# A change to a kernel

A Trainium2 kernel in raw Bass. Each change is traced through the code before it is run; then its result is given, and at the end why.

## The kernel

This version passes the check below. Parts that the changes do not touch are left out, as marked.

~~~python
# ... lines 1 to 3 stand in the diff
from concourse import mybir
F32 = mybir.dt.float32
I32 = mybir.dt.int32
ALU = mybir.AluOpType
ACT = mybir.ActivationFunctionType
AX = mybir.AxisListType
P = 128
SLOTS = 4
GROUP = P * SLOTS
WINDOW = 128
WIDE = 256
# ... lines 15 to 21 stand in the diff
def wait_apart(engine, semaphore, count, waited):
    engine.wait_ge(semaphore, count)
    engine.sem_inc(waited, 1)
def build(nc, x, src, src_tail, dst, dst_tail, weight, weight_tail, attr, w0, b0, w1, b1, w2, b2, out):
    N, D = x.shape
    E = attr.shape[0]
    HID = b1.shape[0] * b1.shape[1]
    HALVES = HID // P
    assert D == P and HALVES == 2
    FULL = E // GROUP
    TAIL = (E - FULL * GROUP) // SLOTS
    NG = FULL + 1
    TURNS = FULL // RING
# ... lines 35 to 47 stand in the diff
    with ctx:
        def sbuf(name, shape, dtype=F32):
            return ctx.enter_context(nc.sbuf_tensor(name, shape, dtype))
        def psum(name, shape):
            return ctx.enter_context(nc.psum_tensor(name, shape, F32))
        def sem(name):
            return ctx.enter_context(nc.semaphore(name))
        sums = sbuf("sums", [P, 2, SUMS])
        src_sb = sbuf("src_sb", [P, NG * SLOTS], I32)
        dst_i = sbuf("dst_i", [P, NG * SLOTS], I32)
        dst_f = sbuf("dst_f", [P, NG * SLOTS])
        local = sbuf("local", [P, NG * SLOTS])
        weight_sb = sbuf("weight_sb", [P, NG * SLOTS])
        attr_sb = sbuf("attr_sb", [P, PAIRS, 2, SLOTS, D])
        rows = sbuf("rows", [P, RING, SLOTS, D])
        staged = sbuf("staged", [P, RING, SLOTS], I32)
        onehot = sbuf("onehot", [P, 2, 2, SLOTS, WINDOW])
        wide_onehot = onehot[:, :, :, :, :].rearrange("p a k s w -> p (a k s w)").rearrange(
# ... lines 66 to 72 stand in the diff
        w0_sb = sbuf("w0_sb", [P, D])
        b0_sb = sbuf("b0_sb", [P, 1])
        w1_sb = sbuf("w1_sb", [P, 2, HID])
        b1_sb = sbuf("b1_sb", [P, HALVES])
        w2_sb = sbuf("w2_sb", [P, HALVES, D])
        b2_sb = sbuf("b2_sb", [1, D])
        ends = sbuf("ends", [P, 2, NG])
# ... lines 80 to 89 stand in the diff
        turns_i = sbuf("turns_i", [1, TURNS + 1, 2], I32)
# ... lines 91 to 113 stand in the diff
        params_loaded = sem("params_loaded")
        attr_loaded = [sem(f"attr_loaded{i}") for i in range(PAIRS)]
        gathered = [sem(f"gathered{i}") for i in range(RING)]
# ... lines 117 to 127 left out
        tables_ready = sem("tables_ready")
        staged_ready = sem("staged_ready")
        onehot_ready = sem("onehot_ready")
# ... lines 131 to 137 stand in the diff
        wide_step = sem("wide_step")
        wide_ready = sem("wide_ready")
# ... lines 140 to 151 stand in the diff
        h_ready = sem("h_ready")
        hT_ready = sem("hT_ready")
        y_ready = sem("y_ready")
        x2_ready = sem("x2_ready")
        x2_stored = sem("x2_stored")
        pool_waited = sem("pool_waited")
        dve_waited = sem("dve_waited")
        pe_waited = sem("pe_waited")
        act_waited = sem("act_waited")
        src_v = src_sb[:, :].rearrange("p (g s) -> p g s", s=SLOTS)
        dst_v = dst_f[:, :].rearrange("p (g s) -> p g s", s=SLOTS)
        local_v = local[:, :].rearrange("p (g s) -> p g s", s=SLOTS)
        attr_pairs = attr[0:FULL * GROUP, :].rearrange("(q a p s) d -> q p a (s d)", a=2, p=P, s=SLOTS)
# ... lines 165 to 190 stand in the diff
            sp.dma_start(weight_sb[0:TAIL, MAIN:], weight_tail).then_inc(weight_loaded, 16)
            def load_attr(q, slot):
                sp.dma_start(attr_sb[:, slot, :, :, :].rearrange("p a s d -> p a (s d)"),
                             attr_pairs[bass.ds(q, 1), :, :, :].rearrange("q p a n -> (q p) a n")
# ... lines 195 to 221 stand in the diff
            wide = sp.value_load(wide_i[0:1, 0:1], min_val=0, max_val=1)
            with sp.If(wide > 0):
                sp.wait_ge(group_summed, NG)
                with sp.Fori(0, FULL) as g:
                    sp.wait_ge(wide_summed, g * WINDOWS)
                    sp.dma_start(attr_sb[:, 0, 0, :, :].rearrange("p s d -> p (s d)"),
                                 attr_groups[bass.ds(g, 1), :, :].rearrange("g p n -> (g p) n")
                                 ).then_inc(wide_attr_loaded, 16)
                sp.wait_ge(wide_summed, FULL * WINDOWS)
# ... lines 231 to 237 stand in the diff
            pool.memset(ident[:, :], 0.0).then_inc(consts_zeroed, 1)
            pool.memset(ones[:, :], 1.0).then_inc(consts_ready, 1)
            pool.memset(eps[:, :], EPS).then_inc(consts_ready, 1)
            pool.iota(iota_i[:, :], pattern=[[1, WIDE]], base=0, channel_multiplier=0).then_inc(consts_ready, 1)
            pool.wait_ge(consts_zeroed, 1)
            pool.affine_select(out=ident[:, :], in_=ident[:, :], compare_op=ALU.not_equal, fill=1.0, base=0,
                               pattern=[[-1, P]], channel_multiplier=1).then_inc(consts_ready, 1)
            def gather(slot, n, semaphore):
                for s in range(SLOTS):
# ... lines 247 to 257 stand in the diff
            with pool.If(wide > 0):
                with pool.Fori(0, FULL) as g:
                    wait_apart(pool, wide_staged, g + 1, pool_waited)
                    gather(0, P, wide_gathered)
                pool.wait_ge(wide_staged, NG)
                gather(0, TAIL, wide_gathered)
        @block.vector
        def _(dve):
            steps = [0]
            def step(instruction):
                steps[0] += 1
                instruction.then_inc(setup_step, 1)
                dve.wait_ge(setup_step, steps[0])
            def stage(g, slot, n=P):
# ... lines 272 to 284 stand in the diff
            nc.vector.memset(ends[:, 1, FULL:NG], -3e4)
            step(nc.vector.tensor_copy(dst_f[0:TAIL, MAIN:], dst_i[0:TAIL, MAIN:]))
            for k, op in enumerate((ALU.min, ALU.max)):
                nc.vector.tensor_reduce(ends[:, k, 0:FULL], dst_v[:, 0:FULL, :], axis=AX.X, op=op)
                nc.vector.tensor_reduce(ends[0:TAIL, k, FULL:NG], dst_v[0:TAIL, FULL:NG, :], axis=AX.X,
# ... lines 290 to 293 left out
            for k, op in enumerate((ALU.min, ALU.max)):
                dve.wait_ge(ends_transposed, k + 1)
                view = ends_ps[:, :].rearrange("p (c e) -> p c e", e=P)
                if CH > 1:
                    nc.vector.tensor_reduce(ends_t[:, k, 0:last], view[:, 0:last, :], axis=AX.X, op=op)
                step(nc.vector.tensor_reduce(ends_t[0:LASTCH, k, last:CH], view[0:LASTCH, last:CH, :],
                                             axis=AX.X, op=op))
                for c in range(CH):
                    n = P if c < last else LASTCH
                    ins = nc.vector.tensor_scalar(diag[0:n, k, c, :], ident[0:n, :], ends_t[0:n, k, c:c + 1], None,
# ... lines 304 to 330 stand in the diff
            step(nc.vector.tensor_copy(ready[0:1, 1:TURNS], blocks_i))
            step(nc.vector.tensor_scalar(ready[0:1, 1:TURNS], ready[0:1, 1:TURNS], any_wide[0:1, 2:3],
                                         float(UNITS - 1), ALU.mult, ALU.min))
            step(nc.vector.memset(ready[0:1, 0:1], 0.0))
# ... lines 335 to 394 stand in the diff
                    min_val=0, max_val=N - 1)[1]
                for k in range(RING):
                    g = t * RING + k
                    if isinstance(g, int) and g + 1 == FULL:
                        make_onehots(FULL, 0, TAIL)
# ... lines 400 to 419 stand in the diff
                with dve.If(go > 0):
                    turn(t, u)
                with dve.Else():
                    turn(t, None)
            go, u = unit_of(dve, TURNS - 1)
            with dve.If(go > 0):
# ... lines 426 to 434 stand in the diff
                    ends_at = (local[0:n, lo:hi], dst_f[0:n, lo:hi])
                    step(nc.vector.tensor_scalar(ends_at[0], ends_at[0], float(WINDOW), None, ALU.is_ge))
                    step(nc.vector.tensor_scalar(ends_at[1], ends_at[1], 1.0, None, ALU.add))
                    step(nc.vector.tensor_tensor(ends_at[1], ends_at[1], ends_at[0], ALU.mult))
                    step(nc.vector.tensor_scalar(ends_at[1], ends_at[1], -1.0, None, ALU.add))
                def wide_group(g, n):
                    wait(dve, wide_summed, g * WINDOWS)
# ... lines 442 to 445 left out
                    with dve.Fori(0, WINDOWS) as v:
                        turn = g * WINDOWS + v
                        dve.wait_ge(wide_step, turn + g + 1)
                        for s in range(SLOTS):
                            at = relative[0:n, s:s + 1]
                            nc.vector.tensor_scalar(wide_onehot[0:n, s, 1, :], iota[0:n, :], at, None, ALU.is_equal)
                            ins = nc.vector.tensor_scalar(wide_onehot[0:n, s, 0, :], iota[0:n, :], at,
                                                          weight_sb[0:n, bass.ds(g * SLOTS + s, 1)],
                                                          ALU.is_equal, ALU.mult)
                        ins.then_inc(wide_ready, 1)
# ... lines 456 to 459 left out
                        at = sums[:, :, bass.ds(v * WIDE, WIDE)]
                        nc.vector.tensor_tensor(at, at, group_ps[0][:, :, :], ALU.add).then_inc(wide_added, 1)
                        dve.wait_ge(wide_added, turn + 1)
# ... lines 463 to 480 stand in the diff
                wait_apart(act, onehot_ready, g + 1, act_waited)
                for s in range(SLOTS):
# ... lines 483 to 510 stand in the diff
                    if isinstance(g, int) and g + 1 == FULL:
                        weigh(FULL, 0, TAIL)
                    else:
                        weigh(g + 1, (k + 1) % 2)
# ... lines 515 to 530 stand in the diff
            act.wait_ge(tables_ready, 1)
            with act.Fori(1, TURNS - 1) as t:
                go, u = unit_of(act, t)
                with act.If(go > 0):
# ... lines 535 to 537 left out
            go, u = unit_of(act, TURNS - 1)
            with act.If(go > 0):
# ... lines 540 to 555 stand in the diff
            pe.wait_ge(consts_ready, 4)
            for k in range(2):
                pe.wait_ge(ends_ready, k + 1)
                wait(pe, ends_reduced, k)
                for c in range(CH):
                    n = P if c < last else LASTCH
# ... lines 562 to 568 stand in the diff
                    ins = nc.tensor.matmul(to[:, c * P:c * P + n], ones[0:n, :], diag[0:n, k, c, 0:n],
                                           start=True, stop=True)
                ins.then_inc(ends_spread, 1)
            def product(slot, kind, data, n=P):
                for s in range(SLOTS):
# ... lines 574 to 611 stand in the diff
                    pe.wait_ge(onehot_ready, g + 1)
                    if k % 2 == 0:
                        pe.wait_ge(attr_loaded[k // 2], 16 * t + 16)
# ... lines 615 to 627 stand in the diff
            turn(0, None)
            pe.wait_ge(tables_ready, 1)
            pe.wait_ge(params_loaded, 16 * 6)
            with pe.Fori(1, TURNS) as t:
# ... lines 632 to 636 left out
            pe.wait_ge(sums_added, FULL - 1)
            pe.wait_ge(onehot_ready, NG)
            pe.wait_ge(attr_loaded[0], 16 * (TURNS + 1))
            product(0, 1, attr_sb[:, 0, 0, :, :], TAIL)
            pe.wait_ge(weighted_ready, NG)
            pe.wait_ge(gathered[0], 16 * SLOTS * (TURNS + 1))
            product(0, 0, rows[:, 0, :, :], TAIL).then_inc(group_summed, 1)
            wide = pe.value_load(wide_i[0:1, 0:1], min_val=0, max_val=1)
            with pe.If(wide > 0):
                def wide_group(g, n):
                    pe.wait_ge(wide_attr_loaded, 16 * g + 16)
                    wait_apart(pe, wide_gathered, 16 * SLOTS * g + 16 * SLOTS, pe_waited)
                    with pe.Fori(0, WINDOWS) as v:
                        pe.wait_ge(wide_ready, g * WINDOWS + v + 1)
                        pe.wait_ge(wide_added, g * WINDOWS + v)
                        for kind, data in ((1, attr_sb[0:n, 0, 0, :, :]), (0, rows[0:n, 0, :, :])):
                            for s in range(SLOTS):
                                ins = nc.tensor.matmul(group_ps[0][:, kind, :], data[:, s, :],
                                                       wide_onehot[0:n, s, kind, :],
                                                       start=(s == 0), stop=(s == SLOTS - 1))
                        ins.then_inc(wide_summed, 1)
# ... lines 658 to 673 stand in the diff
        whole = a[:full * GROUP].reshape(full, P, SLOTS).transpose(1, 0, 2).reshape(P, full * SLOTS)
        return whole, a[full * GROUP:].reshape(-1, SLOTS)
    named = {"x": x}
    for name, a in (("src", src), ("dst", dst), ("weight", edge_weight)):
# ... lines 678 to 700 left out
~~~

## The check

Each version is built for the chip and then run in the instruction-level simulator with its race detector on. The run must end, and the outputs must be finite and agree with the reference within bounds. A version can fail by a data race, a semaphore race, a deadlock, NaN or inf, wrong values, a read of memory that it has not written, or a refusal by the build. The simulator fills memory that was never written with NaN and refuses most reads of bytes that still belong to an earlier tile.

## Change 1, to the kernel above

~~~diff
--- before.py
+++ after.py
@@ -1,3 +1,4 @@
+from collections import namedtuple
 from contextlib import ExitStack
 import numpy as np
 import concourse.bass as bass
@@ -15,7 +16,9 @@
 RING = 6
 PAIRS = RING // 2
 UNIT = 3
+ZEROES = 384
 EPS = 1e-5
+Part = namedtuple("Part", "before first sizes at bank")
 def wait(engine, semaphore, count):
     if not isinstance(count, int) or count > 0:
         engine.wait_ge(semaphore, count)
@@ -35,13 +38,15 @@
     assert FULL % RING == 0 and 0 < TAIL < P and TAIL * SLOTS + FULL * GROUP == E and NG <= 512
     SPAN = UNIT * P
     UNITS = N // SPAN
-    LAST = N - UNITS * SPAN
-    assert 0 < LAST < SPAN
-    WHOLE = [P] * UNIT
-    REST = [P] * (LAST // P) + [LAST % P] * (LAST % P > 0)
+    FIRST_LAST = (UNITS - 1) * SPAN
+    LAST_SIZES = [min(P, N - n) for n in range(FIRST_LAST, N, P)]
+    LAST = len(LAST_SIZES)
+    LASTS = [Part(UNITS - 1 + i, FIRST_LAST + i * P, [n], i, i % 2) for i, n in enumerate(LAST_SIZES)]
+    assert N > UNITS * SPAN and LAST_SIZES[-1] < P
     WINDOWS = -(-N // WIDE)
     SUMS = max(WINDOWS * WIDE, N - 1 + WINDOW)
     SUMS += SUMS % 2
+    ACT_ZEROES = SUMS // 4
     CH = -(-NG // P)
     LASTCH = NG - (CH - 1) * P
     ctx = ExitStack()
@@ -66,7 +71,7 @@
             "p (s k w) -> p s k w", s=SLOTS, k=2)
         ident = sbuf("ident", [P, P])
         ones = sbuf("ones", [P, P])
-        zero = sbuf("zero", [P, 512])
+        zero = sbuf("zero", [P, ZEROES])
         eps = sbuf("eps", [P, 1])
         iota_i = sbuf("iota_i", [P, WIDE], I32)
         iota = sbuf("iota", [P, WIDE])
@@ -80,10 +85,10 @@
         ends_t = sbuf("ends_t", [P, 2, CH])
         diag = sbuf("diag", [P, 2, CH, P])
         base_f = sbuf("base_f", [P, NG])
-        span = sbuf("span", [P, NG])
+        span = ends[:, 0, :]
         any_wide = sbuf("any_wide", [P, 3])
         wide_i = sbuf("wide_i", [1, 1], I32)
-        later = sbuf("later", [1, 2, NG])
+        later = sbuf("later", [1, 2, TURNS])
         ready_i = sbuf("ready_i", [1, TURNS], I32)
         ready = sbuf("ready", [1, TURNS])
         done = sbuf("done", [1, TURNS + 1])
@@ -91,23 +96,25 @@
         base_i = sbuf("base_i", [1, TURNS + 1, RING], I32)
         relative = sbuf("relative", [P, SLOTS])
         x_sb = sbuf("x_sb", [P, UNIT, D])
-        r0T = sbuf("r0T", [P, SPAN])
-        s1 = sbuf("s1", [P, UNIT, D])
-        x1 = sbuf("x1", [P, UNIT, D])
-        x1T = sbuf("x1T", [P, SPAN])
-        hT = sbuf("hT", [P, HALVES, SPAN])
-        s2 = sbuf("s2", [P, UNIT, D])
-        x2 = sbuf("x2", [P, UNIT, D])
-        stats = sbuf("stats", [P, 2, UNIT, 6])
-        moments = sbuf("moments", [P, 2, UNIT, 2])
-        deviation = sbuf("deviation", [P, 2, 2, UNIT])
+        x_last = sbuf("x_last", [P, LAST, D])
+        r0T = sbuf("r0T", [P, LAST * P])
+        s1 = sbuf("s1", [P, LAST, D])
+        x1 = sbuf("x1", [P, LAST, D])
+        x1T = sbuf("x1T", [P, LAST * P])
+        hT = sbuf("hT", [P, HALVES, LAST * P])
+        s2 = sbuf("s2", [P, LAST, D])
+        x2 = sbuf("x2", [P, LAST, D])
+        stats = sbuf("stats", [P, 2, LAST, 6])
+        moments = sbuf("moments", [P, 2, LAST, 2])
+        deviation = sbuf("deviation", [P, 2, 2, LAST])
         group_ps = [psum(f"group_ps{i}", [P, 2, WIDE]) for i in range(2)]
-        z0_ps = psum("z0_ps", [P, 512])
-        r0_ps = psum("r0_ps", [P, 512])
+        z0_ps = [psum("z0_ps", [P, 512]), group_ps[0][:, :, :].rearrange("p a b -> p (a b)")]
+        r0_ps = [psum("r0_ps", [P, 512]), group_ps[1][:, :, :].rearrange("p a b -> p (a b)")]
         x1T_ps = psum("x1T_ps", [P, 512])
         h_ps = [psum(f"h_ps{k}", [P, 512]) for k in range(HALVES)]
         y_ps = psum("y_ps", [P, 512])
         ends_ps = y_ps
+        first_staged = sem("first_staged")
         src_loaded = sem("src_loaded")
         dst_loaded = sem("dst_loaded")
         weight_loaded = sem("weight_loaded")
@@ -131,7 +138,6 @@
         weighted_ready = sem("weighted_ready")
         group_summed = sem("group_summed")
         sums_added = sem("sums_added")
-        sums_final = sem("sums_final")
         wide_attr_loaded = sem("wide_attr_loaded")
         wide_staged = sem("wide_staged")
         wide_gathered = sem("wide_gathered")
@@ -140,12 +146,13 @@
         wide_summed = sem("wide_summed")
         wide_added = sem("wide_added")
         x_loaded = sem("x_loaded")
+        x_last_loaded = sem("x_last_loaded")
         z0_ready = sem("z0_ready")
         r0T_ready = sem("r0T_ready")
         r0_ready = sem("r0_ready")
-        norm_step = sem("norm_step")
-        moments_ready = sem("moments_ready")
-        deviation_ready = sem("deviation_ready")
+        norm_step = [sem(f"norm_step{i}") for i in range(2)]
+        moments_ready = [sem(f"moments_ready{i}") for i in range(2)]
+        deviation_ready = [sem(f"deviation_ready{i}") for i in range(2)]
         x1_ready = sem("x1_ready")
         x1T_ready = sem("x1T_ready")
         x1T_copied = sem("x1T_copied")
@@ -165,26 +172,25 @@
         attr_groups = attr[0:FULL * GROUP, :].rearrange("(g p s) d -> g p (s d)", p=P, s=SLOTS)
         attr_tail = attr[FULL * GROUP:E, :].rearrange("(p s) d -> p (s d)", s=SLOTS)
         MAIN = FULL * SLOTS
-        def by_block(ps):
-            return ps[:, 0:SPAN].rearrange("p (c d) -> p c d", d=P)
+        def by_block(ps, part):
+            return ps[:, 0:len(part.sizes) * P].rearrange("p (c d) -> p c d", d=P)
+        def unit(u):
+            return Part(u, u * SPAN, [P] * UNIT, 0, 0)
         def unit_of(engine, t):
             go, u = nc.values_load_multi_w_load_instructions(
                 turns_i[0:1, bass.ds(t, 1), :].rearrange("a b c -> a (b c)"), engines=[engine.engine],
                 min_val=0, max_val=UNITS - 1)[1]
             return go, u
-        def spans(sizes):
-            full = sum(n == P for n in sizes)
-            return [(P, 0, full)] * (full > 0) + [(sizes[-1], full, full + 1)] * (full < len(sizes))
         def remaining(engine, body):
             first = unit_of(engine, TURNS)[1]
-            with engine.Fori(first, UNITS) as u:
-                body(u, WHOLE)
-            body(UNITS, REST)
+            with engine.If(first < UNITS - 1):
+                with engine.Fori(first, UNITS - 1) as u:
+                    body(unit(u))
         block = ctx.enter_context(nc.Block())
         @block.sync
         def _(sp):
-            sp.dma_start(src_sb[:, 0:MAIN], src).then_inc(src_loaded, 16)
-            sp.dma_start(src_sb[0:TAIL, MAIN:], src_tail).then_inc(src_loaded, 16)
+            sp.dma_start(staged[:, :, :].rearrange("p k s -> p (k s)"), src[:, 0:RING * SLOTS]
+                         ).then_inc(first_staged, 16)
             sp.dma_start(dst_i[:, 0:MAIN], dst).then_inc(dst_loaded, 16)
             sp.dma_start(dst_i[0:TAIL, MAIN:], dst_tail).then_inc(dst_loaded, 16)
             sp.dma_start(weight_sb[:, 0:MAIN], weight).then_inc(weight_loaded, 16)
@@ -195,27 +201,31 @@
                              if not isinstance(q, int) else attr_pairs[q]).then_inc(attr_loaded[slot], 16)
             for j in range(PAIRS):
                 load_attr(j, j)
+            sp.dma_start(src_sb[:, 0:MAIN], src).then_inc(src_loaded, 16)
+            sp.dma_start(src_sb[0:TAIL, MAIN:], src_tail).then_inc(src_loaded, 16)
             for sb, dram in ((w0_sb[:, :], w0), (b0_sb[:, :], b0), (w1_sb[:, :, :], w1), (b1_sb[:, :], b1),
                              (w2_sb[:, :, :], w2), (b2_sb[:, :], b2)):
                 sp.dma_start(sb, dram).then_inc(params_loaded, 16)
-            def load_x(u, sizes):
-                wait(sp, x1_ready, u)
-                for k, (n, lo, hi) in enumerate(spans(sizes)):
-                    sp.dma_start(x_sb[0:n, lo:hi, :],
-                                 x[bass.ds(u * SPAN + lo * P, n * (hi - lo)), :].rearrange(
-                                     "(c p) d -> p c d", p=n)).then_inc(x_loaded, 16)
+            sp.dma_start(x_last[:, 0:LAST - 1, :], x[FIRST_LAST:FIRST_LAST + (LAST - 1) * P, :].rearrange(
+                "(c p) d -> p c d", p=P)).then_inc(x_last_loaded, 16)
+            sp.dma_start(x_last[0:LAST_SIZES[-1], LAST - 1, :], x[FIRST_LAST + (LAST - 1) * P:N, :]
+                         ).then_inc(x_last_loaded, 16)
+            def load_x(part):
+                sp.wait_ge(x1_ready, part.before)
+                sp.dma_start(x_sb[:, :, :], x[bass.ds(part.first, SPAN), :].rearrange("(c p) d -> p c d", p=P)
+                             ).then_inc(x_loaded, 16)
             sp.wait_ge(tables_ready, 1)
             with sp.Fori(0, TURNS - 1) as t:
                 go, u = unit_of(sp, t)
                 with sp.If(go > 0):
-                    load_x(u, WHOLE)
+                    load_x(unit(u))
                 for j in range(PAIRS):
                     q = t * PAIRS + j
                     sp.wait_ge(group_summed, 2 * q + 2)
                     load_attr(q + PAIRS, j)
             go, u = unit_of(sp, TURNS - 1)
             with sp.If(go > 0):
-                load_x(u, WHOLE)
+                load_x(unit(u))
             sp.wait_ge(group_summed, FULL - RING + 2)
             sp.dma_start(attr_sb[0:TAIL, 0, 0, :, :].rearrange("p s d -> p (s d)"), attr_tail
                          ).then_inc(attr_loaded[0], 16)
@@ -231,7 +241,11 @@
                 sp.dma_start(attr_sb[0:TAIL, 0, 0, :, :].rearrange("p s d -> p (s d)"),
                              attr_tail).then_inc(wide_attr_loaded, 16)
             remaining(sp, load_x)
-            sp.wait_ge(x2_stored, 16 * (UNITS + len(spans(REST))))
+            for part in LASTS:
+                sp.wait_ge(x2_ready, part.before + 1)
+                n = part.sizes[0]
+                sp.dma_start(out[part.first:part.first + n, :], x2[0:n, part.at, :]).then_inc(x2_stored, 16)
+            sp.wait_ge(x2_stored, 16 * (UNITS - 1 + LAST))
         @block.gpsimd
         def _(pool):
             pool.memset(zero[:, :], 0.0).then_inc(zero_ready, 1)
@@ -247,11 +261,14 @@
                     pool.indirect_dma_start(rows[0:n, slot, s, :], None, x,
                                             bass.IndirectOffsetOnAxis(ap=staged[0:n, slot, s:s + 1], axis=0)
                                             ).then_inc(semaphore, 16)
-            with pool.Fori(0, TURNS) as t:
+            pool.wait_ge(first_staged, 16)
+            for k in range(RING):
+                gather(k, P, gathered[k])
+            with pool.Fori(1, TURNS) as t:
                 for k in range(RING):
-                    wait_apart(pool, staged_ready, t * RING + k + 1, pool_waited)
+                    wait_apart(pool, staged_ready, (t - 1) * RING + k + 1, pool_waited)
                     gather(k, P, gathered[k])
-            pool.wait_ge(staged_ready, NG)
+            pool.wait_ge(staged_ready, NG - RING)
             gather(0, TAIL, gathered[0])
             pool.wait_ge(tables_ready, 1)
             wide = pool.value_load(wide_i[0:1, 0:1], min_val=0, max_val=1)
@@ -272,13 +289,16 @@
                 nc.vector.tensor_copy(staged[0:n, slot, :], src_sb[0:n, bass.ds(g * SLOTS, SLOTS)]
                                       ).then_inc(staged_ready, 1)
             dve.wait_ge(zero_ready, 1)
-            for lo in range(0, SUMS, 512):
-                hi = min(lo + 512, SUMS)
+            for lo in range(ACT_ZEROES, SUMS, ZEROES):
+                hi = min(lo + ZEROES, SUMS)
                 ins = nc.vector.tensor_copy(sums[:, 1, lo:hi], zero[:, 0:hi - lo])
             ins.then_inc(sums_zeroed, 1)
-            dve.wait_ge(src_loaded, 32)
-            for k in range(RING):
-                stage(k, k)
+            def make_onehots(g, slot, n=P):
+                wait(dve, group_summed, g - 1)
+                at = local[0:n, bass.ds(g * SLOTS, SLOTS)].unsqueeze(2).to_broadcast([n, SLOTS, WINDOW])
+                nc.vector.tensor_tensor(onehot[0:n, slot, 1, :, :],
+                                        iota[0:n, 0:WINDOW].unsqueeze(1).to_broadcast([n, SLOTS, WINDOW]), at,
+                                        ALU.is_equal).then_inc(onehot_ready, 1)
             dve.wait_ge(dst_loaded, 32)
             nc.vector.tensor_copy(dst_f[:, 0:MAIN], dst_i[:, 0:MAIN])
             nc.vector.memset(ends[:, 0, FULL:NG], 3e4)
@@ -304,27 +324,34 @@
                                                   ALU.mult)
                 ins.then_inc(ends_reduced, 1)
             dve.wait_ge(ends_spread, 1)
-            step(nc.vector.tensor_copy(base_f[:, :], z0_ps[:, 0:NG]))
-            for n, lo, hi in ((P, 0, FULL), (TAIL, FULL, NG)):
-                nc.vector.tensor_tensor(local_v[0:n, lo:hi, :], dst_v[0:n, lo:hi, :],
-                                        base_f[0:n, lo:hi].unsqueeze(2).to_broadcast([n, hi - lo, SLOTS]),
-                                        ALU.subtract)
+            step(nc.vector.tensor_copy(base_f[:, :], z0_ps[0][:, 0:NG]))
             nc.vector.tensor_copy(base_i[0:1, :, :].rearrange("a t k -> a (t k)")[:, 0:NG], base_f[0:1, :])
+            for n, lo, hi in ((TAIL, FULL, NG), (P, 0, FULL)):
+                ins = nc.vector.tensor_tensor(local_v[0:n, lo:hi, :], dst_v[0:n, lo:hi, :],
+                                              base_f[0:n, lo:hi].unsqueeze(2).to_broadcast([n, hi - lo, SLOTS]),
+                                              ALU.subtract)
+            step(ins)
+            make_onehots(0, 0)
             dve.wait_ge(ends_spread, 2)
-            step(nc.vector.tensor_tensor(span[:, :], r0_ps[:, 0:NG], base_f[:, :], ALU.subtract))
-            step(nc.vector.tensor_reduce(any_wide[:, 0:1], span[:, :], axis=AX.X, op=ALU.max))
+            step(nc.vector.tensor_tensor(span, r0_ps[0][:, 0:NG], base_f[:, :], ALU.subtract))
+            step(nc.vector.tensor_reduce(any_wide[:, 0:1], span, axis=AX.X, op=ALU.max))
             step(nc.vector.tensor_scalar(any_wide[:, 1:2], any_wide[:, 0:1], float(WINDOW), None, ALU.is_ge))
             nc.vector.tensor_copy(wide_i[0:1, :], any_wide[0:1, 1:2])
             step(nc.vector.tensor_scalar(any_wide[:, 2:3], any_wide[:, 1:2], -1.0, 1.0, ALU.mult, ALU.add))
-            step(nc.vector.tensor_copy(later[0:1, 0, :], base_f[0:1, :]))
+            rest_of = NG - (RING * TURNS - 1)
+            nc.vector.tensor_reduce(later[0:1, 0, 0:TURNS - 1],
+                                    base_f[0:1, RING - 1:RING * TURNS - 1].rearrange("a (t k) -> a t k", k=RING),
+                                    axis=AX.X, op=ALU.min)
+            step(nc.vector.tensor_reduce(later[0:1, 0, TURNS - 1:TURNS], base_f[0:1, NG - rest_of:NG], axis=AX.X,
+                                         op=ALU.min))
             reach, k = 1, 0
-            while reach < NG:
-                nc.vector.tensor_copy(later[0:1, 1 - k, NG - reach:NG], later[0:1, k, NG - reach:NG])
-                step(nc.vector.tensor_tensor(later[0:1, 1 - k, 0:NG - reach], later[0:1, k, 0:NG - reach],
-                                             later[0:1, k, reach:NG], ALU.min))
+            while reach < TURNS:
+                nc.vector.tensor_copy(later[0:1, 1 - k, TURNS - reach:TURNS], later[0:1, k, TURNS - reach:TURNS])
+                step(nc.vector.tensor_tensor(later[0:1, 1 - k, 0:TURNS - reach], later[0:1, k, 0:TURNS - reach],
+                                             later[0:1, k, reach:TURNS], ALU.min))
                 reach, k = 2 * reach, 1 - k
             blocks_i = ready_i[0:1, 1:TURNS]
-            step(nc.vector.tensor_copy(blocks_i, later[0:1, k, RING - 1:RING * (TURNS - 1):RING]))
+            step(nc.vector.tensor_copy(blocks_i, later[0:1, k, 0:TURNS - 1]))
             step(nc.vector.tensor_single_scalar(blocks_i, blocks_i, P.bit_length() - 1, ALU.arith_shift_right))
             step(nc.vector.tensor_scalar(blocks_i, blocks_i, float((1 << 16) // UNIT + 1), None, ALU.mult))
             step(nc.vector.tensor_single_scalar(blocks_i, blocks_i, 16, ALU.arith_shift_right))
@@ -335,60 +362,52 @@
             step(nc.vector.memset(done[0:1, 0:1], 0.0))
             step(nc.vector.tensor_tensor_scan(done[0:1, 1:TURNS + 1], ones[0:1, 0:TURNS], ready[0:1, :], 0.0,
                                               ALU.add, ALU.min))
-            nc.vector.memset(turns_i[0:1, TURNS:TURNS + 1, 0:1], 0)
+            step(nc.vector.memset(turns_i[0:1, TURNS:TURNS + 1, 0:1], 0))
             nc.vector.tensor_copy(turns_i[0:1, :, 1:2].rearrange("a b c -> a (b c)"), done[0:1, :])
             nc.vector.tensor_tensor(turns_i[0:1, 0:TURNS, 0:1].rearrange("a b c -> a (b c)"),
                                     done[0:1, 1:TURNS + 1], done[0:1, 0:TURNS], ALU.subtract
                                     ).then_inc(tables_ready, 1)
             dve.wait_ge(tables_ready, 1)
-            def make_onehots(g, slot, n=P):
-                wait(dve, group_summed, g - 1)
-                at = local[0:n, bass.ds(g * SLOTS, SLOTS)].unsqueeze(2).to_broadcast([n, SLOTS, WINDOW])
-                nc.vector.tensor_tensor(onehot[0:n, slot, 1, :, :],
-                                        iota[0:n, 0:WINDOW].unsqueeze(1).to_broadcast([n, SLOTS, WINDOW]), at,
-                                        ALU.is_equal).then_inc(onehot_ready, 1)
             def add_sums(g, slot, base):
                 at = sums[:, :, bass.ds(base, WINDOW)]
                 wait(dve, sums_added, g)
                 dve.wait_ge(group_summed, g + 1)
                 nc.vector.tensor_tensor(at, at, group_ps[slot][:, :, 0:WINDOW], ALU.add).then_inc(sums_added, 1)
-            def norm_moments(layer, u, sizes, s, sources):
-                count = 6 * u + 3 * layer
-                for n, lo, hi in spans(sizes):
-                    ins = nc.vector.tensor_tensor(s[0:n, lo:hi, :], sources[0][0:n, lo:hi, :],
-                                                  sources[1][0:n, lo:hi, :], ALU.add)
-                ins.then_inc(norm_step, 1)
-                dve.wait_ge(norm_step, count + 1)
-                for c, n in enumerate(sizes):
+            def norm_moments(layer, part, s, sources):
+                steps = norm_step[layer]
+                n = part.sizes[0]
+                at = slice(part.at, part.at + len(part.sizes))
+                nc.vector.tensor_tensor(s[0:n, at, :], sources[0][0:n, :, :], sources[1][0:n, :, :], ALU.add
+                                        ).then_inc(steps, 1)
+                dve.wait_ge(steps, 3 * part.before + 1)
+                for c in range(at.start, at.stop):
                     ins = nc.vector.bn_stats(stats[0:n, layer, c, :], s[0:n, c, :])
-                ins.then_inc(norm_step, 1)
-                wait_apart(dve, norm_step, count + 2, dve_waited)
-                for c, n in enumerate(sizes):
+                ins.then_inc(steps, 1)
+                wait_apart(dve, steps, 3 * part.before + 2, dve_waited)
+                for c in range(at.start, at.stop):
                     ins = nc.vector.bn_aggr(moments[0:n, layer, c, :], stats[0:n, layer, c, :])
-                ins.then_inc(moments_ready, 1)
-            def normalise(layer, u, sizes, s, to, semaphore):
-                count = 6 * u + 3 * layer
-                dve.wait_ge(deviation_ready, 2 * u + layer + 1)
-                for n, lo, hi in spans(sizes):
-                    ins = nc.vector.reciprocal(deviation[0:n, layer, 1, lo:hi], deviation[0:n, layer, 0, lo:hi])
-                ins.then_inc(norm_step, 1)
-                dve.wait_ge(norm_step, count + 3)
-                for c, n in enumerate(sizes):
+                ins.then_inc(moments_ready[layer], 1)
+            def normalise(layer, part, s, to, semaphore):
+                n = part.sizes[0]
+                at = slice(part.at, part.at + len(part.sizes))
+                dve.wait_ge(deviation_ready[layer], part.before + 1)
+                nc.vector.reciprocal(deviation[0:n, layer, 1, at], deviation[0:n, layer, 0, at]
+                                     ).then_inc(norm_step[layer], 1)
+                dve.wait_ge(norm_step[layer], 3 * part.before + 3)
+                for c in range(at.start, at.stop):
                     ins = nc.vector.tensor_scalar(to[0:n, c, :], s[0:n, c, :], moments[0:n, layer, c, 0:1],
                                                   deviation[0:n, layer, 1, c:c + 1], ALU.subtract, ALU.mult)
                 ins.then_inc(semaphore, 1)
-            def residual_0(u, sizes):
-                dve.wait_ge(x_loaded, 16 * (u + len(spans(sizes))))
-                dve.wait_ge(r0_ready, u + 1)
-                norm_moments(0, u, sizes, s1, (by_block(r0_ps), x_sb))
-            def norm_0(u, sizes):
-                normalise(0, u, sizes, s1, x1, x1_ready)
-            def residual_1(u, sizes):
-                dve.wait_ge(y_ready, u + 1)
-                norm_moments(1, u, sizes, s2, (by_block(y_ps), x1))
-            def norm_1(u, sizes):
-                wait(dve, x2_stored, 16 * u)
-                normalise(1, u, sizes, s2, x2, x2_ready)
+            def residual_0(part, own_x):
+                dve.wait_ge(r0_ready, part.before + 1)
+                norm_moments(0, part, s1, (by_block(r0_ps[part.bank], part), own_x))
+            def norm_0(part):
+                normalise(0, part, s1, x1, x1_ready)
+            def residual_1(part):
+                dve.wait_ge(y_ready, part.before + 1)
+                norm_moments(1, part, s2, (by_block(y_ps, part), x1[:, part.at:part.at + len(part.sizes), :]))
+            def norm_1(part):
+                normalise(1, part, s2, x2, x2_ready)
             def turn(t, u):
                 bases = nc.values_load_multi_w_load_instructions(
                     base_i[0:1, bass.ds(t, 1), :].rearrange("a b c -> a (b c)"), engines=[dve.engine],
@@ -400,20 +419,22 @@
                     else:
                         make_onehots(g + 1, (k + 1) % 2)
                     if u is not None and k == 1:
-                        residual_0(u, WHOLE)
+                        dve.wait_ge(x_loaded, 16 * u + 16)
+                        residual_0(unit(u), x_sb)
                     if u is not None and k == RING - 1:
-                        residual_1(u, WHOLE)
+                        residual_1(unit(u))
                     add_sums(g, k % 2, bases[k])
                     if not isinstance(g, int) or g + RING < FULL:
                         stage(g + RING, k)
                     elif g + RING == FULL:
                         stage(FULL, 0, TAIL)
                     if u is not None and k == 1:
-                        norm_0(u, WHOLE)
+                        norm_0(unit(u))
                 if u is not None:
-                    norm_1(u, WHOLE)
+                    dve.wait_ge(x2_stored, 16 * u)
+                    norm_1(unit(u))
             dve.wait_ge(sums_zeroed, 2)
-            make_onehots(0, 0)
+            dve.wait_ge(src_loaded, 32)
             turn(0, None)
             with dve.Fori(1, TURNS - 1) as t:
                 go, u = unit_of(dve, t)
@@ -426,9 +447,10 @@
                 turn(TURNS - 1, u)
             with dve.Else():
                 turn(TURNS - 1, None)
-            add_sums(FULL, 0, dve.value_load(base_i[0:1, TURNS, 0:1], min_val=0, max_val=N - 1))
+            last_base = dve.value_load(base_i[0:1, TURNS, 0:1], min_val=0, max_val=N - 1)
+            wide = dve.value_load(wide_i[0:1, 0:1], min_val=0, max_val=1)
+            add_sums(FULL, 0, last_base)
             dve.wait_ge(sums_added, NG)
-            wide = dve.value_load(wide_i[0:1, 0:1], min_val=0, max_val=1)
             with dve.If(wide > 0):
                 dve.wait_ge(weight_loaded, 32)
                 for n, lo, hi in ((P, 0, MAIN), (TAIL, MAIN, NG * SLOTS)):
@@ -463,18 +485,35 @@
                 with dve.Fori(0, FULL) as g:
                     wide_group(g, P)
                 wide_group(FULL, TAIL)
-            nc.vector.memset(span[0:1, 0:1], 0.0).then_inc(sums_final, 1)
-            def dense(u, sizes):
-                residual_0(u, sizes)
-                norm_0(u, sizes)
-                residual_1(u, sizes)
-                norm_1(u, sizes)
+            def dense(part):
+                dve.wait_ge(x_loaded, 16 * part.before + 16)
+                residual_0(part, x_sb)
+                norm_0(part)
+                residual_1(part)
+                dve.wait_ge(x2_stored, 16 * part.before)
+                norm_1(part)
             remaining(dve, dense)
+            dve.wait_ge(x_last_loaded, 32)
+            dve.wait_ge(x2_stored, 16 * (UNITS - 1))
+            def last_0(i):
+                residual_0(LASTS[i], x_last[:, i:i + 1, :])
+            last_0(0)
+            norm_0(LASTS[0])
+            for i in range(LAST):
+                if i + 1 < LAST:
+                    last_0(i + 1)
+                if i > 0:
+                    norm_1(LASTS[i - 1])
+                if i + 1 < LAST:
+                    norm_0(LASTS[i + 1])
+                residual_1(LASTS[i])
+            norm_1(LASTS[-1])
         @block.scalar
         def _(act):
             act.preload_act_table(ACT.Sqrt)
             act.wait_ge(zero_ready, 1)
-            nc.scalar.activation(sums[:, 0, :], zero[:, 0:1].to_broadcast([P, SUMS]), ACT.Copy
+            nc.scalar.activation(sums[:, 0, :], zero[:, 0:1].to_broadcast([P, SUMS]), ACT.Copy)
+            nc.scalar.activation(sums[:, 1, 0:ACT_ZEROES], zero[:, 0:1].to_broadcast([P, ACT_ZEROES]), ACT.Copy
                                  ).then_inc(sums_zeroed, 1)
             act.wait_ge(weight_loaded, 32)
             def weigh(g, slot, n=P):
@@ -483,28 +522,29 @@
                     ins = nc.scalar.activation(onehot[0:n, slot, 0, s, :], onehot[0:n, slot, 1, s, :], ACT.Copy,
                                                scale=weight_sb[0:n, bass.ds(g * SLOTS + s, 1)])
                 ins.then_inc(weighted_ready, 1)
-            def relu_0(u, n):
-                act.wait_ge(z0_ready, u + 1)
-                nc.scalar.activation(r0T[:, 0:n], z0_ps[:, 0:n], ACT.Relu, bias=b0_sb[:, 0:1]
+            def relu_0(part):
+                n, at = sum(part.sizes), part.at * P
+                act.wait_ge(z0_ready, part.before + 1)
+                nc.scalar.activation(r0T[:, at:at + n], z0_ps[part.bank][:, 0:n], ACT.Relu, bias=b0_sb[:, 0:1]
                                      ).then_inc(r0T_ready, 1)
-            def deviate(layer, u, sizes):
-                act.wait_ge(moments_ready, 2 * u + layer + 1)
-                for n, lo, hi in spans(sizes):
-                    ins = nc.scalar.activation(deviation[0:n, layer, 0, lo:hi], moments[0:n, layer, lo:hi, 1],
-                                               ACT.Sqrt, bias=eps[0:n, :])
-                ins.then_inc(deviation_ready, 1)
-            def copy_x1T(u, n):
-                act.wait_ge(x1T_ready, u + 1)
-                nc.scalar.activation(x1T[:, 0:n], x1T_ps[:, 0:n], ACT.Copy).then_inc(x1T_copied, 1)
-            def relu_1(u, n, k):
-                act.wait_ge(h_ready, HALVES * u + k + 1)
-                nc.scalar.activation(hT[:, k, 0:n], h_ps[k][:, 0:n], ACT.Relu, bias=b1_sb[:, k:k + 1]
+            def deviate(layer, part):
+                n, at = part.sizes[0], slice(part.at, part.at + len(part.sizes))
+                act.wait_ge(moments_ready[layer], part.before + 1)
+                nc.scalar.activation(deviation[0:n, layer, 0, at], moments[0:n, layer, at, 1], ACT.Sqrt,
+                                     bias=eps[0:n, :]).then_inc(deviation_ready[layer], 1)
+            def copy_x1T(part):
+                n, at = sum(part.sizes), part.at * P
+                act.wait_ge(x1T_ready, part.before + 1)
+                nc.scalar.activation(x1T[:, at:at + n], x1T_ps[:, 0:n], ACT.Copy).then_inc(x1T_copied, 1)
+            def relu_1(part, k):
+                n, at = sum(part.sizes), part.at * P
+                act.wait_ge(h_ready, HALVES * part.before + k + 1)
+                nc.scalar.activation(hT[:, k, at:at + n], h_ps[k][:, 0:n], ACT.Relu, bias=b1_sb[:, k:k + 1]
                                      ).then_inc(hT_ready, 1)
-            def store(u, sizes):
-                act.wait_ge(x2_ready, u + 1)
-                for n, lo, hi in spans(sizes):
-                    act.dma_start(out[bass.ds(u * SPAN + lo * P, n * (hi - lo)), :].rearrange(
-                        "(c p) d -> p c d", p=n), x2[0:n, lo:hi, :]).then_inc(x2_stored, 16)
+            def store(part):
+                act.wait_ge(x2_ready, part.before + 1)
+                act.dma_start(out[bass.ds(part.first, SPAN), :].rearrange("(c p) d -> p c d", p=P),
+                              x2[:, 0:UNIT, :]).then_inc(x2_stored, 16)
             def turn(t, u):
                 for k in range(RING):
                     g = t * RING + k
@@ -515,16 +555,16 @@
                     if u is None:
                         continue
                     if k == 0:
-                        relu_0(u, SPAN)
+                        relu_0(unit(u))
                     if k == 1:
-                        deviate(0, u, WHOLE)
+                        deviate(0, unit(u))
                     if k == 2:
-                        copy_x1T(u, SPAN)
+                        copy_x1T(unit(u))
                     if k in (3, 4):
-                        relu_1(u, SPAN, k - 3)
+                        relu_1(unit(u), k - 3)
                     if k == RING - 1:
-                        deviate(1, u, WHOLE)
-                        store(u, WHOLE)
+                        deviate(1, unit(u))
+                        store(unit(u))
             weigh(0, 0)
             turn(0, None)
             act.wait_ge(params_loaded, 16 * 6)
@@ -540,16 +580,29 @@
                 turn(TURNS - 1, u)
             with act.Else():
                 turn(TURNS - 1, None)
-            def dense(u, sizes):
-                n = sum(sizes)
-                relu_0(u, n)
-                deviate(0, u, sizes)
-                copy_x1T(u, n)
-                relu_1(u, n, 0)
-                relu_1(u, n, 1)
-                deviate(1, u, sizes)
-                store(u, sizes)
+            def dense(part):
+                relu_0(part)
+                deviate(0, part)
+                copy_x1T(part)
+                relu_1(part, 0)
+                relu_1(part, 1)
+                deviate(1, part)
+                store(part)
             remaining(act, dense)
+            relu_0(LASTS[0])
+            deviate(0, LASTS[0])
+            relu_0(LASTS[1])
+            for i in range(LAST):
+                copy_x1T(LASTS[i])
+                if i > 0:
+                    deviate(1, LASTS[i - 1])
+                if i + 1 < LAST:
+                    deviate(0, LASTS[i + 1])
+                relu_1(LASTS[i], 0)
+                relu_1(LASTS[i], 1)
+                if i + 2 < LAST:
+                    relu_0(LASTS[i + 2])
+            deviate(1, LASTS[-1])
         @block.tensor
         def _(pe):
             last = CH - 1
@@ -562,7 +615,7 @@
                     ins = nc.tensor.transpose(ends_ps[0:n, c * P:(c + 1) * P], ends[:, k, c * P:c * P + n],
                                               ident[:, :])
                 ins.then_inc(ends_transposed, 1)
-            for k, to in enumerate((z0_ps, r0_ps)):
+            for k, to in enumerate((z0_ps[0], r0_ps[0])):
                 pe.wait_ge(ends_reduced, k + 1)
                 for c in range(CH):
                     n = P if c < last else LASTCH
@@ -574,38 +627,44 @@
                     ins = nc.tensor.matmul(group_ps[slot][:, kind, 0:WINDOW], data[0:n, s, :],
                                            onehot[0:n, slot, kind, s, :], start=(s == 0), stop=(s == SLOTS - 1))
                 return ins
-            def z0(u, n):
-                nc.tensor.matmul(z0_ps[:, 0:n], w0_sb[:, :], sums[:, 0, bass.ds(u * SPAN, n)],
+            def z0(part):
+                n = sum(part.sizes)
+                nc.tensor.matmul(z0_ps[part.bank][:, 0:n], w0_sb[:, :], sums[:, 0, bass.ds(part.first, n)],
                                  start=True, stop=True).then_inc(z0_ready, 1)
-            def r0(u, sizes):
-                pe.wait_ge(r0T_ready, u + 1)
-                for c, n in enumerate(sizes):
-                    ins = nc.tensor.transpose(r0_ps[0:n, c * P:(c + 1) * P], r0T[:, c * P:c * P + n], ident[:, :])
+            def r0(part):
+                pe.wait_ge(r0T_ready, part.before + 1)
+                for c, n in enumerate(part.sizes):
+                    at = (part.at + c) * P
+                    ins = nc.tensor.transpose(r0_ps[part.bank][0:n, c * P:(c + 1) * P], r0T[:, at:at + n],
+                                              ident[:, :])
                 ins.then_inc(r0_ready, 1)
-            def x1_transposed(u, sizes):
-                pe.wait_ge(x1_ready, u + 1)
-                for c, n in enumerate(sizes):
-                    ins = nc.tensor.transpose(x1T_ps[:, c * P:c * P + n], x1[0:n, c, :], ident[0:n, 0:n])
+            def x1_transposed(part):
+                pe.wait_ge(x1_ready, part.before + 1)
+                for c, n in enumerate(part.sizes):
+                    ins = nc.tensor.transpose(x1T_ps[:, c * P:c * P + n], x1[0:n, part.at + c, :], ident[0:n, 0:n])
                 ins.then_inc(x1T_ready, 1)
-            def hidden(u, n, k):
-                nc.tensor.matmul(h_ps[k][:, 0:n], w1_sb[:, 1, k * P:(k + 1) * P], sums[:, 1, bass.ds(u * SPAN, n)],
-                                 start=True, stop=False)
-                pe.wait_ge(x1T_copied, u + 1)
-                nc.tensor.matmul(h_ps[k][:, 0:n], w1_sb[:, 0, k * P:(k + 1) * P], x1T[:, 0:n],
+            def hidden(part, k):
+                n, at = sum(part.sizes), part.at * P
+                nc.tensor.matmul(h_ps[k][:, 0:n], w1_sb[:, 1, k * P:(k + 1) * P],
+                                 sums[:, 1, bass.ds(part.first, n)], start=True, stop=False)
+                pe.wait_ge(x1T_copied, part.before + 1)
+                nc.tensor.matmul(h_ps[k][:, 0:n], w1_sb[:, 0, k * P:(k + 1) * P], x1T[:, at:at + n],
                                  start=False, stop=True).then_inc(h_ready, 1)
-            def y(u, sizes):
-                pe.wait_ge(hT_ready, HALVES * u + HALVES)
-                for c, n in enumerate(sizes):
-                    at = y_ps[0:n, c * P:(c + 1) * P]
-                    nc.tensor.matmul(at, ones[0:1, 0:n], b2_sb[0:1, :], start=True, stop=False)
+            def y(part):
+                pe.wait_ge(hT_ready, HALVES * part.before + HALVES)
+                pe.wait_ge(moments_ready[1], part.before)
+                for c, n in enumerate(part.sizes):
+                    to = y_ps[0:n, c * P:(c + 1) * P]
+                    at = (part.at + c) * P
+                    nc.tensor.matmul(to, ones[0:1, 0:n], b2_sb[0:1, :], start=True, stop=False)
                     for k in range(HALVES):
-                        ins = nc.tensor.matmul(at, hT[:, k, c * P:c * P + n], w2_sb[:, k, :],
+                        ins = nc.tensor.matmul(to, hT[:, k, at:at + n], w2_sb[:, k, :],
                                                start=False, stop=(k == HALVES - 1))
                 ins.then_inc(y_ready, 1)
             def turn(t, u):
                 if u is not None:
                     pe.wait_ge(sums_added, t * RING - 1)
-                    z0(u, SPAN)
+                    z0(unit(u))
                 for k in range(RING):
                     g = t * RING + k
                     wait(pe, sums_added, g - 1)
@@ -615,13 +674,13 @@
                     product(k % 2, 1, attr_sb[:, k // 2, k % 2, :, :])
                     if u is not None:
                         if k == 1:
-                            r0(u, WHOLE)
+                            r0(unit(u))
                         if k == 2:
-                            x1_transposed(u, WHOLE)
+                            x1_transposed(unit(u))
                         if k in (3, 4):
-                            hidden(u, SPAN, k - 3)
+                            hidden(unit(u), k - 3)
                         if k == RING - 1:
-                            y(u, WHOLE)
+                            y(unit(u))
                     pe.wait_ge(weighted_ready, g + 1)
                     pe.wait_ge(gathered[k], 16 * SLOTS * (t + 1))
                     product(k % 2, 0, rows[:, k, :, :]).then_inc(group_summed, 1)
@@ -658,16 +717,29 @@
                 with pe.Fori(0, FULL) as g:
                     wide_group(g, P)
                 wide_group(FULL, TAIL)
-            def dense(u, sizes):
-                n = sum(sizes)
-                z0(u, n)
-                r0(u, sizes)
-                x1_transposed(u, sizes)
-                hidden(u, n, 0)
-                hidden(u, n, 1)
-                y(u, sizes)
-            pe.wait_ge(sums_final, 1)
+                pe.wait_ge(wide_added, NG * WINDOWS)
+                pe.sem_inc(pe_waited, 1)
+            def dense(part):
+                z0(part)
+                r0(part)
+                x1_transposed(part)
+                hidden(part, 0)
+                hidden(part, 1)
+                y(part)
+            pe.wait_ge(sums_added, NG)
             remaining(pe, dense)
+            z0(LASTS[0])
+            z0(LASTS[1])
+            r0(LASTS[0])
+            for i in range(LAST):
+                x1_transposed(LASTS[i])
+                if i + 2 < LAST:
+                    z0(LASTS[i + 2])
+                if i + 1 < LAST:
+                    r0(LASTS[i + 1])
+                hidden(LASTS[i], 0)
+                hidden(LASTS[i], 1)
+                y(LASTS[i])
 def layout(x, src, dst, edge_attr_128, edge_weight, L0_gnn_w, L0_gnn_b, L1_gnn_W1, L1_gnn_b1, L1_gnn_W2, L1_gnn_b2):
     def by_group(a):
         full = a.shape[0] // GROUP
~~~

### Trace

1. Diff in order.
- Header: `ZEROES = 384`, `Part`. Size block: `LAST_SIZES` covers the last whole unit plus the rest, and `LASTS` gives one block per part, alternating bank.
- Buffers: `zero` shrinks, `span` becomes `ends[:, 0, :]`, `later` becomes TURNS wide, `x_last` is new, and `s1`, `x1`, `hT` and the like grow to LAST blocks.
- PSUM: `z0_ps[1]` is `group_ps[0]` and `r0_ps[1]` is `group_ps[1]`.
- Semaphores: `first_staged` and `x_last_loaded` are added, norm semaphores split per layer, `sums_final` is removed.
- SP: first indices go straight to `staged`; `src` loads later; `x_last` loads; SP stores the last blocks.
- Pool: the first RING gathers are unrolled.
- DVE: shared zeroing, early `make_onehots(0, 0)`, shorter suffix minimum, pipelined last blocks.
- ACT and PE: matching pipelines.

2. Do the parts cover N? Units 0..UNITS-2 use `unit(u)`, because `ready` is capped by `float(UNITS - 1)` and `remaining` runs to `UNITS - 1`. `LASTS[i].first = FIRST_LAST + 128 i`. With N = 10000 for instance, UNITS = 26, FIRST_LAST = 9600 and the sizes are 128, 128, 128, 16. LAST is at least 4, since N exceeds UNITS*384, so `x1[:, 0:3]` and `r0T[:, 0:384]` still fit a unit. `before` runs on at 25, 26, 27, 28. An empty range is skipped by `engine.If(first < UNITS - 1)`.

3. First indices. SP writes `staged` [P, 24] from `src[:, 0:24]`, and column g*4+s matches `rearrange("p k s -> p (k s)")`. Pool waits `first_staged, 16`. DVE first overwrites slot 0 through `stage(6, 0)` after `add_sums(0, ...)` waits `group_summed` 1, which PE gives only after `gathered[0]` 64. So the DMA and the gathers that read the slot are over. Counts: turn 0 raises `staged_ready` to 6; Pool at t=1, k=0 waits 1, k=5 waits 6. At the end FULL-RING+1 stages equal `NG - RING`. `src_sb` is first read in turn 0, behind `dve.wait_ge(src_loaded, 32)`.

4. Zeroing. ACT writes `sums[:, 0, :]` and `sums[:, 1, 0:ACT_ZEROES]`; DVE writes the rest in pieces of at most 384, the width of `zero`. The regions are disjoint, and `dve.wait_ge(sums_zeroed, 2)` precedes the first add. ACT's increment sits on its second activation; the Trainium skill's PSUM page calls ScalarE's queue strict FIFO, so it also covers the first.

5. Early `make_onehots(0, 0)`: who writes its inputs? `local` comes from the two subtracts; the loop now ends on (P, 0, FULL), and `step(ins)` waits for that one, later than the TAIL one on the same queue. `base_f` was stepped before. `iota`'s writer is not printed; every other DVE setup line is printed or in the diff, and lines 290 to 293 lie earlier, with several steps between. The verdict does not lean on their contents. `wait(dve, group_summed, -1)` emits nothing. `onehot_ready` reaches 1, and turn 0 adds group 1 next, as before.

6. `span` over `ends[:, 0, :]`: PE's transposes read `ends`, and DVE has waited `ends_transposed` 2 before that point. The write follows `ends_spread` 2. It closes.

7. Suffix minimum. Entry j < TURNS-1 takes groups 5+6j to 10+6j; the slice `RING - 1:RING * TURNS - 1` holds 6(TURNS-1) columns. `rest_of` = FULL+1-(FULL-1) = 2, so the last entry takes groups FULL-1 and FULL. The doubling runs over TURNS, each round stepped. Entry j is then the minimum over groups from 5+6j on, exactly what the strided copy took.

8. Borrowed banks. Does PE write `group_ps[0]` while DVE still reads it? `pe.wait_ge(sums_added, NG)` stands before `remaining` and `z0(LASTS[1])`; with wide, PE also waits `wide_added, NG * WINDOWS`, the count of NG groups by WINDOWS trips. This also replaces `sums_final` for the reads of `sums`. Each group tensor is 2*256 fp32, one bank, so `[:, 0:n]` stays in it.

9. PSUM reuse in the last loop. `z0(LASTS[i+2])` hits the bank read by `relu_0(LASTS[i])`; `r0(LASTS[i])` earlier waited its `r0T_ready`. `r0(LASTS[i+1])` hits the bank read by `residual_0(LASTS[i-1])`; PE has just waited `x1_ready` for i, which DVE gives later. `x1T_ps` is closed by `x1T_copied`, `h_ps` by `hT_ready` in the previous `y`. `y_ps`: DVE may lag, and `pe.wait_ge(moments_ready[1], part.before)` covers it.

10. Deadlock? For i=0: DVE does last_0(0), norm_0(0), last_0(1), norm_0(1), residual_1(0). PE does z0(0), z0(1), r0(0), x1T(0), z0(2), r0(1), hidden(0), y(0). ACT does relu_0(0), deviate(0,0), relu_0(1), copy(0), deviate(0,1), relu_1(0) twice, relu_0(2). last_0(1) needs r0(1), which needs relu_0(1), issued after deviate(0,0), fed by last_0(0). Free. For i=1: DVE last_0(2), norm_1(0), norm_0(2), residual_1(1); ACT copy(1), deviate(1,0), deviate(0,2), relu_1(1), relu_0(3). copy(1) needs norm_0(1), done; deviate(1,0) needs residual_1(0), done; r0(2) follows x1T(1) and z0(3). For i=LAST-1: norm_1(LAST-2) has its deviate in the same ACT trip, then residual_1, and ACT's final `deviate(1, LASTS[-1])` feeds the last `norm_1`. No cycle.

11. Counters. Layer 0 runs moments(i+1) after normalise(i); layer 1 runs norm_1(i) before residual_1(i+1). Each layer adds 3 to its own `norm_step`, so waits 3*before+1, +2, +3 are exact. With one shared semaphore this interleaving would have broken; the split closes it.

12. SBUF reuse between units and last blocks. `x2`: DVE waits `x2_stored, 16 * (UNITS - 1)`, met by ACT's stores alone, since SP's follow later `x2_ready`. `hT`: ACT passed `deviate(1, unit)`, which follows `y_ready`. `r0T`, `x1T` and ACT's read of `moments` close by `moments_ready`, `h_ready` and `deviation_ready`. `x_last` is covered by `x_last_loaded` 32, and the short block is read only on `0:n`. SP's final wait counts UNITS-1+LAST stores, each adding 16, in full.

13. Legality and space. Every PSUM operand belongs to PE, ACT or DVE, with one PSUM input per DVE add. PSUM still has eight banks. SBUF grows by a few KiB of blocks against savings in `span`, `later` and `zero`; N is not printed, so no total is formed.

14. Nothing found fails. The riskiest new access is PE's `z0(LASTS[1])` into `group_ps[0]`, closed by `pe.wait_ge(sums_added, NG)`. The remaining doubt is the unprinted writer of `iota`. The forecast is a pass.

Verdict before the run: it passes the check (chance of passing: 85 in 100).

### Result

The version passed the check.

## Why change 1 passed

A near version was refused by the build:

~~~text
AssertionError: ran out of SBUF while allocating tensor stats (dt.float32[128, 2, 5, 6]); need 240B, have 160B (base=229184, top=229344)
  line 770, in kernel: build(nc, **args)
  line 107, in build: stats = sbuf("stats", [P, 2, LAST, 6])
  line 55, in sbuf: return ctx.enter_context(nc.sbuf_tensor(name, shape, dtype))
~~~

From that version to this one:

~~~diff
--- before.py
+++ after.py
@@ -86,5 +86,5 @@
         diag = sbuf("diag", [P, 2, CH, P])
         base_f = sbuf("base_f", [P, NG])
-        span = sbuf("span", [P, NG])
+        span = ends[:, 0, :]
         any_wide = sbuf("any_wide", [P, 3])
         wide_i = sbuf("wide_i", [1, 1], I32)
@@ -334,6 +334,6 @@
             make_onehots(0, 0)
             dve.wait_ge(ends_spread, 2)
-            step(nc.vector.tensor_tensor(span[:, :], r0_ps[0][:, 0:NG], base_f[:, :], ALU.subtract))
-            step(nc.vector.tensor_reduce(any_wide[:, 0:1], span[:, :], axis=AX.X, op=ALU.max))
+            step(nc.vector.tensor_tensor(span, r0_ps[0][:, 0:NG], base_f[:, :], ALU.subtract))
+            step(nc.vector.tensor_reduce(any_wide[:, 0:1], span, axis=AX.X, op=ALU.max))
             step(nc.vector.tensor_scalar(any_wide[:, 1:2], any_wide[:, 0:1], float(WINDOW), None, ALU.is_ge))
             nc.vector.tensor_copy(wide_i[0:1, :], any_wide[0:1, 1:2])
~~~

The tightest place is SBUF space. The passing code sets `span = ends[:, 0, :]`, a view with no bytes of its own. The near version had `span = sbuf("span", [P, NG])`, NG*4 bytes per partition, and was refused while allocating `stats`: "need 240B, have 160B". The message gives LAST as 5. With `moments` and `deviation` at 80 B each, the last three tensors need 400 B where 160 B were left, so at least 240 B had to be freed (padding aside); the pass shows that dropping `span` freed enough. NG itself is not printed. The rule, from the message, is that every tensor must fit below the builder's top address.

The alias is sound because the subtract into `span` comes after `dve.wait_ge(ends_transposed, k + 1)` for both k, so PE has finished reading `ends`, and after the DVE reductions that fill it. Nothing printed reads `ends` afterwards; the later matmuls take `diag`. The subtract also waits `ends_spread` 2.

The pipelined last blocks hold as well: `pe.wait_ge(sums_added, NG)` guards the borrowed group banks, and the separate `norm_step` per layer keeps the counts exact.

On a chip. No chip run of this version is shown, and a pass in the simulator leaves that open.

The trace in hindsight. The forecast was right. Steps 3, 4, 6 and 8 to 12 close ordering risks; space, the risk the near version met, was not closed.

Step 13 says "SBUF grows by a few KiB". With LAST = 5 from the message the growth is 10,912 B: 2,560 for `x_last`, 6 × 1,024 for `r0T`, `s1`, `x1`, `x1T`, `s2` and `x2`, 2,048 for `hT`, and 160 for the three small tensors, before savings in `zero`, `span` and `later`. It rightly says that N is not printed.

Step 6 proves the alias safe without seeing that it was needed for room. Step 5 leaves the writer of `iota` to unprinted lines; the pass settles that doubt in the simulator.

To carry over. When a change widens many SBUF buffers and turns one tensor into a view of another, check both that the view's old readers are waited for and that the bytes saved are what lets the last small tensors fit.
